# A change to a kernel

A Trainium2 kernel in raw Bass. Each change is traced through the code before it is run; then its result is given, and at the end why.

## The inputs

The reference program's inputs, by name, type and shape:

~~~text
x: float32 [8, 256, 128]
ctx_1024: float32 [8, 512, 128]
mask_1x1xSxS2_ik0: int32 [1, 1, 256, 512]
mask_Bx1x1xS2_if1: int32 [8, 1, 1, 512]
L0_xattn_wq: float32 [128, 128]
L0_xattn_bq: float32 [128]
L0_xattn_wk: float32 [128, 128]
L0_xattn_bk: float32 [128]
L0_xattn_wv: float32 [128, 128]
L0_xattn_bv: float32 [128]
L0_xattn_wo: float32 [128, 128]
L0_xattn_bo: float32 [128]
L0_ffn_W_in: float32 [128, 512]
L0_ffn_b_in: float32 [512]
L0_ffn_W_out: float32 [512, 128]
L0_ffn_b_out: float32 [128]
L1_xattn_wq: float32 [128, 128]
L1_xattn_bq: float32 [128]
L1_xattn_wk: float32 [128, 128]
L1_xattn_bk: float32 [128]
L1_xattn_wv: float32 [128, 128]
L1_xattn_bv: float32 [128]
L1_xattn_wo: float32 [128, 128]
L1_xattn_bo: float32 [128]
L1_ffn_gate_w: float32 [128, 8]
L1_ffn_gate_b: float32 [8]
L1_ffn_w1: float32 [8, 128, 512]
L1_ffn_b1: float32 [8, 512]
L1_ffn_w2: float32 [8, 512, 128]
L1_ffn_b2: float32 [8, 128]
L1_ffn_ws1: float32 [128, 512]
L1_ffn_bs1: float32 [512]
L1_ffn_ws2: float32 [512, 128]
L1_ffn_bs2: float32 [128]
L2_xattn_Wq_w: float32 [128, 128]
L2_xattn_Wq_b: float32 [128]
L2_xattn_Wk_w: float32 [128, 128]
L2_xattn_Wk_b: float32 [128]
L2_xattn_Wv_w: float32 [128, 128]
L2_xattn_Wv_b: float32 [128]
L2_xattn_Wo_w: float32 [128, 128]
L2_xattn_Wo_b: float32 [128]
L2_ffn_ln1_scale: float32 [128]
L2_ffn_ln1_shift: float32 [128]
L2_ffn_wq: float32 [128, 128]
L2_ffn_wk: float32 [128, 128]
L2_ffn_wv: float32 [128, 128]
L2_ffn_wo: float32 [128, 128]
L2_ffn_bo: float32 [128]
L2_ffn_ln2_scale: float32 [128]
L2_ffn_ln2_shift: float32 [128]
L2_ffn_gate_w: float32 [128, 8]
L2_ffn_w1: float32 [8, 128, 256]
L2_ffn_w2: float32 [8, 128, 256]
L2_ffn_w3: float32 [8, 256, 128]
L3_xattn_Wv: float32 [8, 8]
L3_xattn_Wk: float32 [8, 8]
L3_xattn_Wq: float32 [8, 8]
L3_xattn_Wo: float32 [128, 128]
L3_xattn_bo: float32 [128]
L3_ffn_Wr: float32 [8, 128]
L3_ffn_br: float32 [8]
L3_ffn_W1: float32 [8, 512, 128]
L3_ffn_b1: float32 [8, 512]
L3_ffn_W2: float32 [8, 128, 512]
L3_ffn_b2: float32 [8, 128]
L3_ffn_ln_w: float32 [128]
L3_ffn_ln_b: float32 [128]
~~~

## The kernel

This version passes the check below. Parts that the changes do not touch are left out, as marked.

~~~python
from contextlib import ExitStack
import concourse.bass as bass
from concourse import mybir
F32 = mybir.dt.float32
F32R = mybir.dt.float32r
BF16 = mybir.dt.bfloat16
I32 = mybir.dt.int32
U32 = mybir.dt.uint32
ALU = mybir.AluOpType
ACT = mybir.ActivationFunctionType
AX = mybir.AxisListType
B, S, D, SK = 8, 256, 128, 512
H, DH = 16, 8
NT = B * S // 128
QT = S // 128
HG = 4
STRIP = 32
K_ROWS = (1, 1 + 2 * DH, 1 + DH)
Q_ROWS = (1, 1 + DH, 1 + 2 * DH)
MAX_ROW = 1 + 3 * DH
MASK_ROWS = (0, MAX_ROW + 3)
NG = H // HG
TB = 4
NBLK = NT // TB
E = 8
MASKED = -float(2 ** 100)
ROUND = 1.5 * 2 ** 23
A8, A16 = 127.0, 32767.0
# ... lines 29 to 40 left out
BIASED = ("A0", "A1", "A2")
PHASES = ["A0", "F0", "A1", "F1", "A2", "AS", "F2", "A3", "F3"]
def att_counts(ph):
    nkt = ATT[ph]["nk"] // 128
    stats = 2 if ph == "A2" else 1
    return dict(
# ... lines 47 to 51 left out
        rstd_done=stats, mask_conv=1 if ph == "A3" else 0,
# ... lines 53 to 76 left out
        for ph in PHASES:
# ... lines 78 to 82 left out
    def start(self, name, ph):
        return self.base[ph].get(name, 0)
    def at(self, name, ph, b, k=0):
        b = b.b if isinstance(b, Batch) else b
        return self.base[ph].get(name, 0) + b * self.per[ph][name] + (k + 1)
class Batch:
    def __init__(self, off):
        self.b, self.half, self.parity = off, off // 2, off % 2
    def __add__(self, n):
        return Batch(self.b + n)
class Links:
    def __init__(self, eng, sem):
        self.eng, self.sem, self.n = eng, sem, 0
    def __call__(self, ins):
        self.until(self.mark(ins))
    def mark(self, ins):
        self.n += 1
        ins.then_inc(self.sem, 1)
        return self.n
    def until(self, mark):
        self.eng.wait_ge(self.sem, mark)
# ... lines 104 to 106 left out
def build(nc, t, out):
    cnt = Counts()
    with ExitStack() as ctx:
        def sb(name, shape, dt=F32):
            return ctx.enter_context(nc.sbuf_tensor(name, shape, dt))
        def sem(name):
            return ctx.enter_context(nc.semaphore(name))
        sig = {n: sem(n) for n in cnt.names}
        x_tok = sb("x_tok", [128, NT, D])
# ... lines 116 to 121 left out
        q_lo = sb("q_lo", [128, S], F32R)
        kf = sb("kf", [128, SK])
        k_hi = sb("k_hi", [128, SK], F32R)
        k_lo = sb("k_lo", [128, SK], F32R)
# ... lines 126 to 128 left out
        vaug = [sb(f"vaug{p}", [128, 4, H, 32]) for p in range(2)]
        prob = sb("prob", [128, 2, HG, 4 * S])
# ... lines 131 to 137 left out
        junk = sb("junk", [128, 3, SK], BF16)
# ... lines 139 to 148 left out
        w_ffn = sb("w_ffn", [128, 9 * 1024])
# ... lines 150 to 156 left out
        ident = sb("ident", [128, 128])
        ident_b = sb("ident_b", [128, 128], BF16)
        ident_r = sb("ident_r", [128, 128], F32R)
        ones_row = sb("ones_row", [1, SK])
        fixed = sb("fixed", [1, 2, 128])
        iota_e = sb("iota_e", [128, E])
        w_att = {a: sb(f"w_{a}", [128, 4, 128]) for a in ("A0", "A1", "A3")}
# ... lines 164 to 182 left out
        w2 = sb("w2", [128, 2, TB])
        eq = sb("eq", [128, 2, TB, E])
        comb = sb("comb", [128, TB, E + 1])
        combT = kf[0:E + 1, :]
# ... lines 187 to 193 stand in the diff
        awo = sb("awo", [128, 2, 4])
        svec = sb("svec", [128, 8])
        boutb = sb("boutb", [128, D])
        ps_s = [ctx.enter_context(nc.psum_tensor(f"ps_s{i}", [128, 512], F32)) for i in range(3)]
        ps_t = [ctx.enter_context(nc.psum_tensor(f"ps_t{i}", [128, 512], F32)) for i in range(3)]
        ps_h = [*ps_t, ps_s[2]]
        ps_av = ctx.enter_context(nc.psum_tensor("ps_av", [128, 512], F32))
        ps_m = ctx.enter_context(nc.psum_tensor("ps_m", [128, 512], F32))
        scratch = {n: nc.dram_tensor(f"{n}_parts", (2, H * STRIP, w), F32).ap() for n, w in (("q", S), ("k", SK))}
        ctx_in = [sem(f"ctx_in{p}") for p in range(2)]
# ... lines 204 to 210 stand in the diff
        mask_in = sem("mask_in")
        loaded_first = sem("loaded_first")
        bv_widened = sem("bv_widened")
        bias_made = sem("bias_made")
        loaded = sem("loaded")
        bd_loaded = sem("bd_loaded")
        watt_in = {a: sem(f"watt_in_{a}") for a in ("A2", "AS")}
        w_in = {ph: sem(f"w_in_{ph}") for ph in ("F0", "F1", "F2", "F3")}
# ... lines 219 to 226 stand in the diff
        bias_scaled = sem("bias_scaled")
        x_loaded = sem("x_loaded")
        stored = sem("stored")
        ATTS = [p for p in PHASES if p in ATT]
        def loads_until(ph, bt):
            return 16 * 2 * (ATTS.index(ph) * (B // 2) + bt.half + 1)
        def saved(ph, bt):
            return 16 * 3 * (ATTS.index(ph) * (B // 2) + bt.half + 1)
        def context_in(ph, bt):
            n = sum(a != "AS" for a in ATTS[:ATTS.index(ph)])
            return 16 * (n * (B // 2) + bt.half + 1)
        def wait(eng, name, value):
            if not (isinstance(value, int) and value <= 0):
                eng.wait_ge(sig[name], value)
# ... lines 241 to 265 left out
        def later(bt, g, n):
            return bt + (g + n) // NG, (g + n) % NG
        def turns(ph):
            return (E + 1, 3) if ph == "F1" else (E, 2)
        def first_weights(ph, e):
            if ph == "F2":
                return w_ffn[:, 0:4096].rearrange("p (t e f) -> p t e f", t=2, e=E)[:, :, e, :]
            return w_ffn[:, 512 * e:512 * (e + 1)].rearrange("p (t f) -> p t f", t=2)
        def halves(buf):
            return buf.rearrange("p (t f) -> p t f", t=2)
        def kt_of(ph, k):
            if ATT[ph]["nk"] == SK:
                return k
            return k // 2 if k % 2 == 0 else None
# ... lines 280 to 300 stand in the diff
                for i, w in enumerate(("ln1_scale", "ln1_shift", "ln2_scale", "ln2_shift")):
                    sp.dma_start(ln_cols[:, i:i + 1], t[w].rearrange("(d o) -> d o", o=1)).then_inc(loaded, 16)
                for i, w in enumerate(("F1_gate", "F2_gate", "F3_gate")):
                    sp.dma_start(gate[:, i, :], t[w]).then_inc(loaded, 16)
                for i, w in enumerate(("F1_gate_b", "F3_gate_b")):
                    sp.dma_start(gate_bb[:, i, :], t[w].rearrange("(o e) -> o e", o=1).to_broadcast([128, E])).then_inc(loaded, 16)
                for i, w in enumerate(("ln_w", "ln_b")):
                    sp.dma_start(lnw[:, i, :], t[w].rearrange("(o e) -> o e", o=1).to_broadcast([128, D])).then_inc(loaded, 16)
                sp.dma_start(boutb[:, :], t["F0_b2"].rearrange("(o e) -> o e", o=1).to_broadcast([128, D])).then_inc(loaded, 16)
                sp.dma_start(mask_q[:, :, :].bitcast(I32), t["mask_q"].rearrange("(c p) k -> p c k", p=128)).then_inc(loaded, 16)
                sp.dma_start(mask_T_i, t["mask_T"].rearrange("(c p) q -> p c q", p=128)).then_inc(loaded, 16)
                for i, w in enumerate("qkv"):
                    for h in range(H):
                        sp.dma_start(w_att["A3"][DH * h:DH * h + DH, i, DH * h:DH * h + DH], t[f"A3_{w}"]).then_inc(bd_loaded, 16)
            def load_ffn(ph, part):
                done = w_in[ph]
                if ph == "F0":
                    sp.dma_start(w_ffn[:, 0:512], t["F0_w1"]).then_inc(done, 16)
                    sp.dma_start(w_ffn[:, 512:1024].rearrange("p (c d) -> p c d", c=4), t["F0_w2"].rearrange("(c p) d -> p c d", p=128)).then_inc(done, 16)
                    sp.dma_start(b1c[:, 0:4], t["F0_b1"]).then_inc(done, 16)
                    return
                if part == 0:
                    wait(sp, "y_ready", cnt.start("y_ready", ph))
                    wait(sp, "h_done", cnt.start("h_done", ph))
                own = range(2 * part, 2 * part + 2)
                if ph in ("F1", "F3"):
                    ne = 9 if ph == "F1" else 8
                    sp.dma_start(w_ffn[:, 1024 * part:1024 * (part + 1)].rearrange("p (e f) -> p e f", e=2),
                                 t[f"{ph}_w1"][2 * part:2 * part + 2].rearrange("e d f -> d e f")).then_inc(done, 16)
                    for e in own:
                        sp.dma_start(w_ffn[:, 512 * (ne + e):512 * (ne + e + 1)].rearrange("p (c d) -> p c d", c=4), t[f"{ph}_w2"][e].rearrange("(c p) d -> p c d", p=128)).then_inc(done, 16)
                    if part == 0:
                        sp.dma_start(b1c[:, 0:32], t[f"{ph}_b1"]).then_inc(done, 16)
                        sp.dma_start(b2r[0:E, :], t[f"{ph}_b2"]).then_inc(done, 16)
                if ph == "F1" and part == 3:
                    sp.dma_start(w_ffn[:, 4096:4608], t["F1_ws1"]).then_inc(done, 16)
                    sp.dma_start(w_ffn[:, 512 * 17:512 * 18].rearrange("p (c d) -> p c d", c=4), t["F1_ws2"].rearrange("(c p) d -> p c d", p=128)).then_inc(done, 16)
                    sp.dma_start(b1c[:, 32:36], t["F1_bs1"]).then_inc(done, 16)
                    sp.dma_start(b2r[E:E + 1, :], t["F1_bs2"].rearrange("(o d) -> o d", o=1)).then_inc(done, 16)
                if ph == "F2":
                    if part < 2:
                        w = ("F2_w1", "F2_w2")[part]
                        sp.dma_start(w_ffn[:, 2048 * part:2048 * (part + 1)].rearrange("p (e f) -> p e f", e=E), t[w].rearrange("e d f -> d e f")).then_inc(done, 16)
                    for e in own:
                        sp.dma_start(w_ffn[:, 4096 + 256 * e:4096 + 256 * (e + 1)].rearrange("p (c d) -> p c d", c=2), t["F2_w3"][e].rearrange("(c p) d -> p c d", p=128)).then_inc(done, 16)
            def load_context(ph, bt):
                if ph == "AS":
                    return
                p = bt.parity
                sp.dma_start(ctxT[:, p, :], t["ctxT"][bass.ds(bt.b, 1)].rearrange("o d k -> d (o k)")).then_inc(ctx_in[p], 16)
                if ph == "A3":
                    sp.dma_start(mrow_i[:, :], t["mask_k"][bass.ds(bt.b, 1)].to_broadcast([H, SK])).then_inc(mask_in, 16)
# ... lines 353 to 369 left out
            def save_mask(bt):
                p = bt.parity
                wait(sp, "mask_conv", cnt.at("mask_conv", "A3", bt))
                for r in MASK_ROWS:
                    sp.dma_start(scratch["k"][p].rearrange("(h r) w -> h r w", h=H)[:, r, :], mrow[:, p, :]).then_inc(mask_saved[p], 16)
            def load_strips(ph, bt):
# ... lines 376 to 380 left out
                for g in range(NG):
                    sp.dma_start(kst[p][:, g, 0:nk].bitcast(F32), scratch["k"][p][128 * g:128 * (g + 1), 0:nk]).then_inc(stacked[p][g], 16)
                    sp.dma_start(qst[p][:, g, :].bitcast(F32), scratch["q"][p][128 * g:128 * (g + 1), :]).then_inc(stacked[p][g], 16)
            def first_contexts(ph):
                load_context(ph, Batch(0))
                if ph == "A3":
                    wait(sp, "mask_conv", cnt.at("mask_conv", ph, 0))
                load_context(ph, Batch(1))
            def next_context(ph, bt):
                wait(sp, "v_ready", cnt.at("v_ready", ph, bt + -2))
# ... lines 391 to 411 stand in the diff
                    wait(sp, "st_ready", cnt.start("st_ready", ph))
                    save_k(ph, Batch(0))
                    save_q(ph, Batch(0))
                    load_strips(ph, Batch(0))
                    next_context(ph, Batch(2))
                    if ph == "A3":
                        save_mask(Batch(1))
                    save_k(ph, Batch(1))
                    save_q(ph, Batch(1))
                    load_strips(ph, Batch(1))
# ... lines 422 to 442 left out
            for blk in range(NBLK):
                sp.wait_ge(sig["x_new"], cnt.at("x_new", "F3", blk))
                sp.dma_start(out_tiles[:, bass.ds(blk * TB, TB), :], x_tok[:, bass.ds(blk * TB, TB), :]).then_inc(stored, 16)
            sp.wait_ge(stored, 16 * NBLK)
        @block.gpsimd
        def _(pool):
# ... lines 449 to 455 left out
            pool.memset(w_att["A3"][:, 0:3, :], 0.0).then_inc(rows_made, 1)
# ... lines 457 to 469 left out
            pool.memset(comb[:, :, E:E + 1], 1.0).then_inc(setup_pool, 1)
            def power(ph, b, k, first, n):
                pool.wait_ge(sig["var_done"], cnt.at("var_done", ph, b, k))
                pool.tensor_tensor(rstd[:, bass.ds(first, n)], veps[:, bass.ds(first, n)], neg_half[:, 0:n], ALU.pow)\
                    .then_inc(sig["rstd_done"], 1)
# ... lines 475 to 477 left out
            def prepare_masks(bt):
# ... lines 479 to 481 left out
                pool.tensor_scalar(mrow[:, bt.parity, :], mrow_i[:, :], 0.0, MASKED / 2, ALU.is_equal, ALU.mult).then_inc(sig["mask_conv"], 1)
            def saved_last(saves, ph, bt):
                if bt.b:
                    pool.wait_ge(saves[1 - bt.parity], saved(ph, bt + -1))
                elif ph != "A0":
                    pool.wait_ge(saves[1], saved(ATTS[ATTS.index(ph) - 1], Batch(B - 1)))
            def split_k(ph, bt):
# ... lines 489 to 493 left out
                pool.tensor_tensor(k_lo[:, 0:nk], kf[:, 0:nk], k_hi[:, 0:nk].bitcast(F32), ALU.subtract).then_inc(sig["k_lo_done"], 1)
            def split_q(ph, bt):
# ... lines 496 to 499 left out
                pool.tensor_tensor(q_lo[:, :], qf[:, :], q_hi[:, :].bitcast(F32), ALU.subtract).then_inc(sig["q_lo_done"], 1)
            def split_maxima(ph, bt, g):
                buf = g % 2
                neg, rest = (m[:, buf, :].rearrange("p (q j) -> p q j", q=QT) for m in (mx, mrest))
                part = [mpart[:, buf, :, MAX_ROW + c:MAX_ROW + c + STRIP * (HG - 1) + 1:STRIP] for c in range(3)]
                pool.wait_ge(sig["max_done"], cnt.at("max_done", ph, bt, 8 * g + 7))
                wait(pool, "mt_ready", cnt.at("mt_ready", ph, bt, g) - 2)
                link(pool.tensor_copy(part[0], neg))
                link(pool.tensor_tensor(rest, neg, part[0], ALU.subtract))
                link(pool.tensor_copy(part[1], rest))
# ... lines 510 to 516 stand in the diff
                    ins = pool.tensor_scalar(xn[:, q, :], src[:, n, :], means[:, n:n + 1], rstd[:, n:n + 1], ALU.subtract, ALU.mult)
                ins.then_inc(sig["xn_done"], 1)
            def normalise_inner(ph, bt):
                pool.wait_ge(sig["rstd_done"], cnt.at("rstd_done", ph, bt, 0))
                for q in range(QT):
                    n = bt.b * QT + q
                    ins = pool.tensor_scalar(y_tok[:, n, :], x_tok[:, n, :], means[:, n:n + 1], rstd[:, n:n + 1], ALU.subtract, ALU.mult)
                ins.then_inc(sig["inner_done"], 1)
            def add_bias(ph, bt):
                dst = (y_tok if ph == "AS" else x_tok)[:, bt.b * QT:(bt.b + 1) * QT, :]
                wait(pool, "bias_ready", cnt.at("bias_ready", ph, 0))
                wait(pool, "xn_done", cnt.at("xn_done", ph, bt))
                pool.tensor_tensor(dst, dst, bo_bc[:, ATTS.index(ph) % 2:ATTS.index(ph) % 2 + 1, :].to_broadcast([128, QT, D]), ALU.add)\
                    .then_inc(sig["bias_in"], 1)
            def attention(ph):
                b0, b1 = Batch(0), Batch(1)
                if ph != "AS":
                    if ph == "A3":
                        prepare_masks(b0)
                    normalise_batch(ph, b0)
# ... lines 537 to 542 stand in the diff
                        split_maxima(ph, b0, g)
                def result_power(bt):
                    power(ph, bt, 0, bt.b * QT, QT)
                    if ph in ("A0", "A2"):
                        normalise_inner(ph, bt)
                def body(bt, first, last):
                    nph, nbt = following(ph, bt, 2)
                    for g in range(NG):
# ... lines 551 to 580 left out
            def experts(ph):
                ne, turn = turns(ph)
                def low_weights(blk, e):
                    wh, wl = w_parts[e % turn]
                    pool.wait_ge(sig["wh_done"], cnt.at("wh_done", ph, blk, e))
                    pool.tensor_tensor(halves(wl), first_weights(ph, e), halves(wh.bitcast(F32)), ALU.subtract).then_inc(sig["wl_done"], 1)
                def low_tokens(blk):
                    pool.wait_ge(sig["fxt_read"], cnt.at("fxt_read", ph, blk))
                    pool.tensor_tensor(x_lo[:, :], xfT[:, :], x_hi[:, :].bitcast(F32), ALU.subtract).then_inc(sig["xl_done"], 1)
# ... lines 590 to 598 left out
                pool.wait_ge(w_in[ph], W_PARTS[ph] * 16)
                for e in range(turn):
                    low_weights(0, e)
                low_tokens(0)
# ... lines 603 to 614 stand in the diff
                elif ph == "F0":
                    for i in range(2):
                        pool.wait_ge(max_given, i + 1)
                        pool.partition_all_reduce(aall[:, i:i + 1], amx[:, i:i + 1], 128, bass.bass_isa.ReduceOp.absmax).then_inc(max_all, 1)
                    for blk in range(NBLK):
# ... lines 620 to 623 left out
        def _(act):
            def exponentials(ph, bt, g, n):
# ... lines 626 to 631 left out
                nc.scalar.activation(row[:, S * kt:S * kt + w], ps_t[TURN[unit(ph, g, n) % 8]][:, 0:w], ACT.Exp).then_inc(sig["exp_done"], 1)
            def misc(what, ph, bt):
                nk = ATT[ph]["nk"]
                if what == "XT":
# ... lines 636 to 638 left out
                    if ph == "AS":
                        nc.scalar.activation(xnT[:, :], ps_m[:, 0:S], ACT.Identity, bias=ln_cols[:, 1:2],
                                             scale=ln_cols[:, 0:1]).then_inc(sig["xt_read"], 1)
                    else:
                        nc.scalar.activation(xnT[:, :], ps_m[:, 0:S], ACT.Copy).then_inc(sig["xt_read"], 1)
                elif what == "Q":
                    wait(act, "q_ready", cnt.at("q_ready", ph, bt))
                    wait(act, "q_lo_done", cnt.at("q_lo_done", ph, bt) - 1)
                    nc.scalar.activation(qf[:, :], ps_m[:, 0:S], ACT.Identity, bias=b_att[ph][:, 0:1],
                                         scale=ATT[ph]["scale"]).then_inc(sig["q_read"], 1)
                elif what == "K":
                    wait(act, "k_ready", cnt.at("k_ready", ph, bt))
                    wait(act, "k_lo_done", cnt.at("k_lo_done", ph, bt) - 1)
# ... lines 652 to 657 stand in the diff
                elif what == "ONT":
                    wait(act, "ont_ready", cnt.at("ont_ready", ph, bt))
                    wait(act, "o_ready", cnt.at("o_ready", ph, bt) - 1)
                    nc.scalar.activation(o_nT[:, :], ps_m[:, 0:S], ACT.Copy).then_inc(sig["ont_read"], 1)
            def read_values(ph, bt, g):
# ... lines 663 to 665 left out
                nc.scalar.activation(avs[:, g, :], ps_av[:, 0:S], ACT.Copy).then_inc(sig["av_read"], 1)
            def maxima_T(ph, bt, g):
                wait(act, "mt_ready", cnt.at("mt_ready", ph, bt, g))
                nc.scalar.activation(qmx[:, g % 2, :], ps_m[:, 0:S], ACT.Copy).then_inc(sig["mt_read"], 1)
            def attention(ph):
                b0 = Batch(0)
                if ph != "AS":
                    if ph in BIASED:
                        wait(act, "bias_in", cnt.start("bias_in", ph))
# ... lines 675 to 680 stand in the diff
                    vph, vbt = following(ph, bt, 1)
                    table = slots(nph or ph)
                    for g in range(NG):
                        nxt = unit_after(ph, bt, last, g, 1)
# ... lines 685 to 717 left out
            def quantised_ffn():
# ... lines 719 to 722 left out
                def body(blk):
                    for c in range(4):
                        wait(act, "h_ready", cnt.at("h_ready", ph, blk, c))
                        nc.scalar.activation(hid[:, c, bass.ds(blk * 512, 512)], ps_h[c][:, :],
                                             ACT.Gelu, bias=b1c[:, c:c + 1], scale=svec[:, c:c + 1]).then_inc(sig["h_done"], 1)
                for blk in range(NBLK):
                    body(blk)
            def experts(ph):
                ne, turn = turns(ph)
                def high_weights(e):
                    nc.scalar.activation(halves(w_parts[e % turn][0]), first_weights(ph, e), ACT.Copy).then_inc(sig["wh_done"], 1)
# ... lines 734 to 752 left out
                act.wait_ge(w_in[ph], W_PARTS[ph] * 16)
# ... lines 754 to 759 left out
            act.wait_ge(loaded_first, 16 * N_FIRST)
            act.wait_ge(setup_pool, 1)
# ... lines 762 to 772 left out
        def _(pe):
# ... lines 774 to 789 left out
            def scores_T(ph, bt, g, n, c):
# ... lines 791 to 799 left out
                dst = bank[:, S * c:S * (c + 1) - seen(ph, kt)]
                mm = pe.matmul(dst, kst[p][strip, g, kt * 128:(kt + 1) * 128], qmx[strip, g % 2, seen(ph, kt):],
                               start=mask in (None, "keys") or mask == "causal" and c == 0, stop=mask in (None, "keys") or mask == "full" and c == 1)
                if mask == "causal" and c == 1:
                    mm = pe.matmul(bank[:, :].rearrange("p (c s) -> p c s", c=2)[:, :, 0:128], ident_b[:, :],
                                   caus_T[:, 0:1, 0:128].to_broadcast([128, 2, 128]), start=False, stop=True)
                if c == 1:
                    mm.then_inc(sig["st_ready"], 1)
            def full_mask(ph, bt, g, n):
                turn, kp = unit(ph, g, n) % 8, n // HG
                wait(pe, "exp_done", cnt.at("exp_done", ph, bt, unit(ph, g, n)) - BACK[turn])
                pe.matmul(ps_t[TURN[turn]][:, :].rearrange("p (c s) -> p c s", c=2), ident_b[:, :], mask_T[:, 2 * kp:2 * kp + 2, :],
                          start=True, stop=False)
# ... lines 813 to 818 stand in the diff
                wait(pe, "exp_done", cnt.at("exp_done", ph, bt, unit(ph, g, HG * (kt // 2) + HG - 1)))
                buf = g % 2
                for j in range(HG):
                    mm = pe.matmul(ps_av[32 * j:32 * j + 32, q0:S], vaug[p][:, kt, HG * g + j, :],
                                   prob[:, buf, j, S * kt:S * (kt + 1) - q0], start=(kt == 0), stop=(kt == nkt - 1))
                mm.then_inc(sig["av_ready"], 1)
            def maxima_T(ph, bt, g):
                take_misc("mt_read", cnt.at("mt_read", ph, bt, g))
                wait(pe, "msplit", cnt.at("msplit", ph, bt, g))
                pe.matmul(ps_m[:, 0:S], ident_r[:, :], qst[bt.parity][:, g, :], start=True, stop=False)
                for q in range(QT):
                    mm = pe.matmul(ps_m[:, 128 * q:128 * (q + 1)], mpart[:, g % 2, q, :], ident_b[:, :], start=False, stop=q == QT - 1)
                mm.then_inc(sig["mt_ready"], 1)
            def output_bias(ph):
                take_misc("bias_ready", cnt.at("bias_ready", ph, 0))
                mm = pe.matmul(ps_m[:, 0:D], ones_row[:, 0:128], bo_att[ph][:, :], start=True, stop=ph not in BIASED)
                if ph in BIASED:
                    pe.wait_ge(bv_widened, BIASED.index(ph) + 1)
                    mm = pe.matmul(ps_m[:, 0:D], bv_wide[:, :], w_att[ph][:, 3, :], start=False, stop=True)
                mm.then_inc(bias_made, 1)
            def misc(what, ph, bt):
                nk, p = ATT[ph]["nk"], bt.parity
                w = w_att[ph]
                if what == "XT":
                    take_misc("xt_read", cnt.at("xt_read", ph, bt))
                    wait(pe, "xn_done", cnt.at("xn_done", ph, bt))
                    for q in range(QT):
                        mm = pe.transpose(ps_m[:, 128 * q:128 * (q + 1)], xn[:, q, :], ident[:, :])
                    mm.then_inc(sig["xt_ready"], 1)
                elif what == "Q":
                    take_misc("q_read", cnt.at("q_read", ph, bt))
                    wait(pe, "xt_read", cnt.at("xt_read", ph, bt))
                    pe.matmul(ps_m[:, 0:S], w[:, 0, :], xnT[:, :], start=True, stop=True).then_inc(sig["q_ready"], 1)
# ... lines 852 to 859 left out
                elif what == "V":
                    take_misc("v_read", cnt.at("v_read", ph, bt))
                    for kt in range(nk // 128):
                        src = (xnT if ph == "AS" else ctxT[:, p, :])
                        mm = pe.matmul(ps_m[:, 128 * kt:128 * (kt + 1)], src[:, 128 * kt:128 * (kt + 1)], w[:, 2, :],
                                       start=True, stop=True)
                    mm.then_inc(sig["v_ready"], 1)
                elif what in ("AVT0", "AVT1"):
                    q = int(what[-1])
                    take_misc("on_done", cnt.at("on_done", ph, bt, q))
                    wait(pe, "av_read", cnt.at("av_read", ph, bt, NG - 1))
                    for g in range(NG):
                        mm = pe.transpose(ps_m[:, 128 * g:128 * (g + 1)], avs[:, g, 128 * q:128 * (q + 1)], ident[:, :])
                    mm.then_inc(sig["avt_ready"], 1)
                elif what == "ONT":
                    take_misc("ont_read", cnt.at("ont_read", ph, bt))
                    wait(pe, "on_done", cnt.at("on_done", ph, bt, 1))
                    for q in range(QT):
                        mm = pe.transpose(ps_m[:, 128 * q:128 * (q + 1)], o_n[:, q, :], ident[:, :])
                    mm.then_inc(sig["ont_ready"], 1)
                elif what == "O":
                    take_misc("x_new", cnt.at("x_new", ph, bt))
                    wait(pe, "ont_read", cnt.at("ont_read", ph, bt))
                    for q in range(QT):
                        dst = ps_m[:, 128 * q:128 * (q + 1)]
                        mm = pe.matmul(dst, o_nT[:, 128 * q:128 * (q + 1)], w[:, 3, :], start=True, stop=True)
                    mm.then_inc(sig["o_ready"], 1)
            def attention(ph):
# ... lines 888 to 891 left out
                if ph == "A2":
                    for a in watt_in:
                        pe.wait_ge(watt_in[a], 64)
                b0 = Batch(0)
                for what in () if ph == "AS" else ("K", "XT", "Q", "V"):
                    misc(what, ph, b0)
# ... lines 898 to 910 stand in the diff
                    nph, nbt = following(ph, bt, 2)
                    vph, vbt = following(ph, bt, 1)
                    table = slots(nph or ph)
                    for g in range(NG):
# ... lines 915 to 917 left out
                        for k in range(4):
                            kt = kt_of(ph, k)
                            for half in range(2):
                                if ph == "A2" and half == 0:
# ... lines 922 to 953 left out
            def turn_block(ph, blk):
                wait(pe, "xn_done", cnt.at("xn_done", ph, blk))
                for q in range(TB):
                    mm = pe.transpose(ps_m[:, 128 * q:128 * (q + 1)], xf[:, q, :], ident[:, :])
                mm.then_inc(sig["fxt_ready"], 1)
            def quantised_ffn():
# ... lines 960 to 970 left out
                def output(blk, p):
# ... lines 972 to 974 left out
                    for q in range(TB):
                        for c in range(4):
                            mm = pe.matmul(ps_s[p][:, 128 * q:128 * (q + 1)], hq[:, c, 128 * q:128 * (q + 1)],
                                           w_ffn[:, 512 + 128 * c:512 + 128 * (c + 1)], start=(c == 0), stop=(c == 3))
                    mm.then_inc(sig["y_ready"], 1)
                for blk in range(NBLK):
                    output(blk, blk % 2)
            def experts(ph):
# ... lines 983 to 986 left out
                def first_product(blk, e):
                    w_hi, w_lo = w_parts[e % turn]
                    wait(pe, "wl_done", cnt.at("wl_done", ph, blk, e))
                    for n, (w, x) in enumerate(((w_lo, x_hi), (w_hi, x_hi), (w_hi, x_lo))):
                        if e == 0 and n == 2:
                            wait(pe, "xl_done", cnt.at("xl_done", ph, blk))
                        for c in range(4):
# ... lines 994 to 996 left out
                            mm = pe.matmul(ps_h[c][:, :], w[:, 128 * c:128 * (c + 1)], x[:, :], start=(n == 0), stop=(n == 2))
                            if n == 2:
                                mm.then_inc(sig["h_ready"], 1)
                def second_product(blk, n, e):
# ... lines 1001 to 1008 left out
                    for q in range(TB):
                        dst = ps_s[n % 2][:, 128 * q:128 * (q + 1)]
                        if bias:
                            mm = pe.matmul(dst, combT[:, 128 * q:128 * (q + 1)] if ph == "F1" else combT[0:E, 128 * q:128 * (q + 1)],
                                           b2r[:, :] if ph == "F1" else b2r[0:E, :], start=True, stop=e is None)
                        for c in range(nc_h if e is not None else 0):
                            w2c = w_ffn[:, w2_at + 128 * (nc_h * e + c):w2_at + 128 * (nc_h * e + c + 1)]
                            mm = pe.matmul(dst, h[:, c, 128 * q:128 * (q + 1)], w2c,
                                           start=(c == 0 and not bias), stop=(c == nc_h - 1))
                    mm.then_inc(sig["y_ready"], 1)
                def body(blk, last):
# ... lines 1020 to 1022 left out
                    for q in range(TB):
                        mm = pe.matmul(ps_av[:, E * q:E * (q + 1)], xfT[:, 128 * q:128 * (q + 1)], gate[:, gi, :], start=True, stop=True)
                    mm.then_inc(sig["lg_ready"], 1)
                    for e in range(ne):
                        if e + 1 < ne:
                            first_product(blk, e + 1)
                        if e == 5 and ph != "F2":
                            wait(pe, "comb_done", cnt.at("comb_done", ph, blk))
                            for q in range(TB):
                                mm = pe.transpose(ps_av[0:E + 1, 128 * q:128 * (q + 1)], comb[:, q, :], ident[:, :])
                            mm.then_inc(sig["ct_ready"], 1)
# ... lines 1034 to 1038 left out
                pe.wait_ge(w_in[ph], W_PARTS[ph] * 16)
# ... lines 1040 to 1045 left out
            pe.matmul(ps_t[1][:, :], fixed[:, 1, :], ones_row[:, :], start=True, stop=True).then_inc(rows_made, 1)
            pe.wait_ge(setup_pool, 1)
            pe.wait_ge(loaded_first, 16 * N_FIRST)
            for ph in PHASES:
                if ph == "A3":
                    pe.wait_ge(bd_loaded, 16 * 3 * H)
# ... lines 1052 to 1059 left out
        def _(dve):
# ... lines 1061 to 1074 left out
            def keep_statistics(first, n):
                link.until(since["aggregate"])
                dve.tensor_scalar(veps[:, bass.ds(first, n)], mv[:, 0:n, 1], EPS, None, ALU.add)
                dve.tensor_copy(means[:, bass.ds(first, n)], mv[:, 0:n, 0]).then_inc(sig["var_done"], 1)
            def all_statistics(srcs, first):
                statistics(0, srcs)
                statistics(1, srcs)
                keep_statistics(first, len(srcs))
# ... lines 1083 to 1087 left out
            def result_statistics(ph, bt, step):
# ... lines 1089 to 1093 left out
                    statistics(0, tiles_y if ph == "AS" else tiles)
# ... lines 1095 to 1098 left out
                elif step == 3 and ph in ("A0", "A2"):
                    wait(dve, "inner_done", cnt.at("inner_done", ph, bt))
                    if ph == "A0":
                        since["inner"] = link.mark(dve.tensor_reduce(amx_b[:, bt.b:bt.b + 1], y_tok[:, first:first + QT, :], AX.XY, ALU.max,
                                                                     apply_absolute_value=True))
# ... lines 1104 to 1109 left out
            def output_bias(ph):
# ... lines 1111 to 1113 left out
                dve.tensor_copy(bo_bc[:, n % 2, :], ps_m[:, 0:D]).then_inc(sig["bias_ready"], B)
            def maximum(ph, bt, g, i):
# ... lines 1116 to 1122 left out
                if mask in (None, "keys"):
                    dve.tensor_reduce(mx[:, buf, i:i + 1], src, AX.X, ALU.max, negate=True).then_inc(sig["max_done"], 1)
# ... lines 1125 to 1128 left out
            def misc(what, ph, bt):
                if what in ("AVT0", "AVT1"):
                    q = int(what[-1])
                    wait(dve, "avt_ready", cnt.at("avt_ready", ph, bt, q))
                    src = ps_m[:, :].rearrange("p (h r) -> p h r", h=H)
                    link(dve.reciprocal(rsum[:, :].rearrange("p (h o) -> p h o", o=1), src[:, :, DH:DH + 1]))
                    dve.tensor_tensor(o_n[:, q, :].rearrange("p (h d) -> p h d", h=H), src[:, :, 0:DH],
                                      rsum[:, :].rearrange("p (h o) -> p h o", o=1).to_broadcast([128, H, DH]), ALU.mult)\
                       .then_inc(sig["on_done"], 1)
                elif what == "O":
                    wait(dve, "o_ready", cnt.at("o_ready", ph, bt))
                    wait(dve, "bias_in", cnt.at("bias_in", ph, bt))
# ... lines 1141 to 1158 stand in the diff
                link(dve.tensor_scalar(awo[:, 1, :], awo[:, 1, :], A8, None, ALU.mult))
                link(dve.tensor_tensor(w2v, w2v, awo[:, 1, :].rearrange("p (c o) -> p c o", o=1).to_broadcast([128, 4, D]), ALU.mult))
                link(dve.tensor_scalar(w2w, w2w, ROUND, ROUND, ALU.add, ALU.subtract))
                link(dve.tensor_scalar(w2w, w2w, -A8 - 1.0, A8, ALU.max, ALU.min))
                link(dve.tensor_scalar(awo[:, 0, :], awo[:, 0, :], 1.0 / A8, None, ALU.mult))
                link(dve.tensor_tensor(w2v, w2v, awo[:, 0, :].rearrange("p (c o) -> p c o", o=1).to_broadcast([128, 4, D]), ALU.mult))
                link(dve.memset(amx[:, :], 0.0))
            def convert_rest():
                dve.wait_ge(loaded, 16 * N_LOADED)
                for a in ("A1", "A2"):
                    dve.tensor_scalar(b_att[a][:, 0:1], b_att[a][:, 0:1], ATT[a]["scale"], None, ALU.mult).then_inc(bias_scaled, 1)
                dve.tensor_scalar(mask_q[:, :, :], mask_q[:, :, :].bitcast(I32), 0.0, MASKED, ALU.is_equal, ALU.mult)
                link(dve.tensor_scalar(mask_T[:, :, :], mask_T_i, 0.0, MASKED, ALU.is_equal, ALU.mult))
            def attention(ph):
                b0 = Batch(0)
                wait(dve, "x_new", cnt.start("x_new", ph))
                wait(dve, "rstd_done", cnt.start("rstd_done", ph))
# ... lines 1176 to 1212 left out
            def quantised_ffn():
# ... lines 1214 to 1225 left out
                dve.tensor_scalar(svec[:, 0:4], svec[:, 0:4], svec[:, 5:6], None, ALU.mult).then_inc(svec_done, 1)
                def quantise_x(blk):
                    wait(dve, "fxt_ready", cnt.at("fxt_ready", ph, blk) - 1)
                    rounded(xf[:, :, :], y_tok[:, bass.ds(blk * TB, TB), :], svec[:, 4:5]).then_inc(sig["xn_done"], 1)
# ... lines 1230 to 1243 left out
                def quantise_h(blk, p):
                    hq = w_ffn[:, 1024 + 2048 * p:1024 + 2048 * (p + 1)].rearrange("p (c s) -> p c s", c=4)
                    wait(dve, "y_ready", cnt.at("y_ready", ph, blk) - 2)
                    rounded(hq, hid[:, :, bass.ds(blk * 512, 512)], svec[:, 4:5]).then_inc(sig["hq_done"], 1)
                def add(blk, p):
# ... lines 1249 to 1254 left out
                    dve.tensor_tensor(dst, dst, acc[:, :, :], ALU.add).then_inc(sig["x_new"], 1)
# ... lines 1256 to 1262 left out
            def experts(ph):
# ... lines 1264 to 1273 left out
                def gates(blk):
# ... lines 1275 to 1286 left out
                    dve.tensor_tensor(dlt[:, :], top[:, :, 1], top[:, :, 0], ALU.subtract).then_inc(sig["lg_read"], 1)
# ... lines 1288 to 1298 left out
                    dve.tensor_tensor(comb[:, :, 0:E], eq[:, 0, :, :], eq[:, 1, :, :], ALU.add).then_inc(sig["comb_done"], 1)
                    wait(dve, "comb_done", cnt.at("comb_done", ph, blk))
                def gated(blk, e):
                    h = prob[:, e % 2, :, :].rearrange("p j s -> p (j s)")[:, 0:2048].rearrange("p (c s) -> p c s", c=4)
                    wait(dve, "h_ready", cnt.at("h_ready", ph, blk, 4 * e + 3))
                    for c in range(2):
                        wait(dve, "h_done", cnt.at("h_done", ph, blk, 2 * e + c))
                        dve.tensor_tensor(h[:, c, :], ps_h[2 + c][:, :], h[:, 2 + c, :], ALU.mult).then_inc(sig["g_done"], 1)
# ... lines 1307 to 1322 left out
                def result(blk, n_last):
# ... lines 1324 to 1328 left out
                    if ph == "F3":
# ... lines 1330 to 1333 left out
                        dve.tensor_scalar(vepsb[:, :], mvb[:, :, 1], 1e-12, None, ALU.add).then_inc(sig["var2_done"], 1)
# ... lines 1335 to 1340 left out
                    dve.tensor_tensor(dst, dst, acc[:, :, :], ALU.add).then_inc(sig["x_new"], 1)
# ... lines 1342 to 1344 left out
                def body(blk, last):
# ... lines 1346 to 1348 left out
                    for e in range(ne):
                        if ph == "F2" and e + 1 < ne:
                            gated(blk, e + 1)
                        if e == 5 and ph != "F2":
                            wait(dve, "ct_ready", cnt.at("ct_ready", ph, blk))
                            dve.tensor_copy(combT[:, :], ps_av[0:E + 1, :]).then_inc(sig["ct_read"], 1)
# ... lines 1355 to 1360 left out
                wait(dve, "x_new", cnt.start("x_new", ph))
                wait(dve, "rstd_done", cnt.start("rstd_done", ph))
                norm(0)
                for blk in range(NBLK - 1):
# ... lines 1365 to 1385 stand in the diff
                elif ph == "F0":
                    quantised_ffn()
                else:
# ... lines 1389 to 1418 left out
    for ph, pre in (("A0", "L0_xattn_w{}"), ("A1", "L1_xattn_w{}"), ("A2", "L2_xattn_W{}_w")):
        for w in "qkvo":
            t[f"{ph}_{w}"] = c(a[pre.format(w)].T)
    for ph, pre in (("A0", "L0_xattn_b{}"), ("A1", "L1_xattn_b{}"), ("A2", "L2_xattn_W{}_b")):
# ... lines 1423 to 1438 left out
~~~

## The check

Each version is built for the chip and then run in the instruction-level simulator with its race detector on. The run must end, and the outputs must be finite and agree with the reference within bounds. A version can fail by a data race, a semaphore race, a deadlock, NaN or inf, wrong values, a read of memory that it has not written, or a refusal by the build. The simulator fills memory that was never written with NaN and refuses most reads of bytes that still belong to an earlier tile.

## Change 1, to the kernel above

~~~diff
--- before.py
+++ after.py
@@ -187,7 +187,9 @@
         b1c = sb("b1c", [128, 9 * 4])
         b2r = sb("b2r", [E + 1, D])
         lnw = sb("lnw", [128, 2, D])
+        rows_k, rows_q = prob[:, 1, 3, 0:SK], prob[:, 1, 3, SK:SK + S]
         amx = sb("amx", [128, 8])
+        aw1 = sb("aw1", [128, 2, 4])
         amx_b = sb("amx_b", [128, B])
         aall = sb("aall", [128, 8])
         awq = w_ffn[:, 5120:5632]
@@ -204,7 +206,7 @@
         q_saved = [sem(f"q_saved{p}") for p in range(2)]
         k_saved = [sem(f"k_saved{p}") for p in range(2)]
         stacked = [[sem(f"stacked{p}_{g}") for g in range(NG)] for p in range(2)]
-        strips_filled = sem("strips_filled")
+        strips_filled = [sem(f"strips_filled{p}") for p in range(2)]
         rows_made = sem("rows_made")
         rows_filled = sem("rows_filled")
         mask_saved = [sem(f"mask_saved{p}") for p in range(2)]
@@ -219,8 +221,11 @@
         setup_pool = sem("setup_pool")
         pool_chain = sem("pool_chain")
         dve_chain = sem("dve_chain")
-        col_absmax = sem("col_absmax")
-        w_cols = sem("w_cols")
+        w1_across = sem("w1_across")
+        w1_rounded = sem("w1_rounded")
+        w1_turned = sem("w1_turned")
+        w1_back = sem("w1_back")
+        vaug_set = sem("vaug_set")
         max_given = sem("max_given")
         max_all = sem("max_all")
         svec_done = sem("svec_done")
@@ -280,21 +285,21 @@
         block = ctx.enter_context(nc.Block())
         @block.sync
         def _(sp):
-            sp.dma_start(x_tok[:, :, :], t["x"].rearrange("b (q p) d -> p (b q) d", p=128)).then_inc(x_loaded, 16)
+            x_tiles = t["x"].rearrange("b (q p) d -> p (b q) d", p=128)
             def load_attention(a, done):
                 for i, w in enumerate("qkvo"):
-                    if a in ("A0", "A1") or a == "A3" and w == "o":
+                    if a == "A0" and w != "k" or a == "A1" or a == "A3" and w == "o":
                         sp.dma_start(w_att[a][:, i, :], t[f"{a}_{w}"]).then_inc(done, 16)
                 if a in BIASED:
                     for i, w in enumerate("qkv"):
                         sp.dma_start(b_att[a][:, i:i + 1], t[f"{a}_b{w}"].rearrange("(d o) -> d o", o=1)).then_inc(done, 16)
                 sp.dma_start(bo_att[a][:, :], t[f"{a}_bo"].rearrange("(o d) -> o d", o=1)).then_inc(done, 16)
-            load_attention("A0", loaded_first)
-            sp.wait_ge(rows_filled, 2)
-            for p in range(2):
-                for n, fill, w in (("q", q_lo, S), ("k", k_lo, SK)):
-                    rest = scratch[n][p].rearrange("(g r) w -> r g w", g=NG)
-                    sp.dma_start(rest, fill[:, 0:w].bitcast(F32).rearrange("r (o w) -> r o w", o=1).to_broadcast([128, NG, w])).then_inc(strips_filled, 16)
+            def fill_rows(p):
+                for n, fill, w in (("q", rows_q, S), ("k", rows_k, SK)):
+                    rest = scratch[n][p].rearrange("(h r) w -> r h w", h=H)
+                    for r0, r1 in ((0, 1), (MAX_ROW, STRIP)):
+                        sp.dma_start(rest[r0:r1], fill[r0:r1, :].rearrange("r (o w) -> r o w", o=1).to_broadcast([r1 - r0, H, w]))\
+                          .then_inc(strips_filled[p], 16)
             def load_rest():
                 for a in ("A1", "A2", "AS", "A3"):
                     load_attention(a, loaded)
@@ -391,21 +396,31 @@
                 if ph == "A3":
                     wait(sp, "mask_conv", cnt.at("mask_conv", ph, bt + -1))
                 load_context(ph, bt)
+            sp.dma_start(w_att["A0"][:, 1, :], t["A0_k"]).then_inc(loaded_first, 16)
+            load_context("A0", Batch(0))
+            sp.dma_start(x_tok[:, 0:TB, :], x_tiles[:, 0:TB, :]).then_inc(x_loaded, 16)
+            load_attention("A0", loaded_first)
+            sp.wait_ge(rows_filled, 2)
+            fill_rows(0)
+            load_ffn("F0", 0)
+            sp.dma_start(x_tok[:, TB:NT, :], x_tiles[:, TB:NT, :]).then_inc(x_loaded, 16)
+            load_context("A0", Batch(1))
+            fill_rows(1)
             for ph in PHASES:
                 if ph not in ATT:
                     continue
                 if ph != "AS":
                     if ph != "A0":
                         wait(sp, "v_ready", cnt.start("v_ready", ph))
-                    first_contexts(ph)
+                        first_contexts(ph)
                     if ph in ("A1", "A2"):
                         wait(sp, "o_ready", cnt.start("o_ready", ph))
                         a = {"A1": "A2", "A2": "AS"}[ph]
                         for i, w in enumerate("qkvo"):
                             sp.dma_start(w_att[a][:, i, :], t[f"{a}_{w}"]).then_inc(watt_in[a], 16)
                     if ph == "A0":
-                        load_ffn("F0", 0)
-                        sp.wait_ge(strips_filled, 16 * 4)
+                        for p in range(2):
+                            sp.wait_ge(strips_filled[p], 16 * 4)
                     if ph == "A3":
                         wait(sp, "max_done", cnt.start("max_done", ph))
                         save_mask(Batch(0))
@@ -510,7 +525,10 @@
                 pool.tensor_tensor(part[2], rest, part[1], ALU.subtract).then_inc(sig["msplit"], 1)
             def normalise_batch(ph, bt):
                 src = y_tok if ph == "AS" else x_tok
-                wait(pool, "rstd_done", cnt.start("rstd_done", ph) if ph != "AS" else cnt.at("rstd_done", "A2", bt, 1))
+                if ph == "AS":
+                    wait(pool, "rstd_done", cnt.at("rstd_done", "A2", bt, 1))
+                else:
+                    wait(pool, "rstd_done", bt.b // 2 + 1 if ph == "A0" else cnt.start("rstd_done", ph))
                 wait(pool, "xt_ready", cnt.at("xt_ready", ph, bt) - 1)
                 for q in range(QT):
                     n = bt.b * QT + q
@@ -537,6 +555,8 @@
                     split_k(ph, b0)
                     split_q(ph, b0)
                     normalise_batch(ph, b1)
+                    if ph == "A0":
+                        set_values(1)
                     if ph == "A3":
                         prepare_masks(b1)
                     for g in range(2):
@@ -603,12 +623,17 @@
                 for blk in range(NBLK - 1):
                     body(blk, False)
                 body(NBLK - 1, True)
-            for blk in range(NBLK):
+            def first_power(blk):
                 pool.wait_ge(sig["var_done"], blk + 1)
                 pool.tensor_tensor(rstd[:, TB * blk:TB * (blk + 1)], veps[:, TB * blk:TB * (blk + 1)], neg_half[:, :], ALU.pow)\
                     .then_inc(sig["rstd_done"], 1)
-            pool.wait_ge(w_in["F0"], 48)
-            pool.partition_all_reduce(awq[:, :], w_ffn[:, 0:512], 128, bass.bass_isa.ReduceOp.absmax).then_inc(col_absmax, 1)
+            def set_values(p):
+                link(pool.memset(vaug[p][:, :, :, :], 0.0))
+                pool.memset(vaug[p][:, :, :, DH:DH + 1], 1.0).then_inc(vaug_set, 1)
+            first_power(0)
+            set_values(0)
+            for blk in range(1, NBLK):
+                first_power(blk)
             for ph in PHASES:
                 if ph in ATT:
                     attention(ph)
@@ -652,6 +677,8 @@
                     nc.scalar.activation(kf[:, 0:nk], ps_m[:, 0:nk], ACT.Identity, bias=b_att[ph][:, 1:2]).then_inc(sig["k_read"], 1)
                 elif what == "V":
                     wait(act, "v_ready", cnt.at("v_ready", ph, bt))
+                    if ph == "A0" and bt.b < 2:
+                        act.wait_ge(vaug_set, bt.b + 1)
                     nkt = nk // 128
                     nc.scalar.activation(vaug[bt.parity][:, 0:nkt, :, 0:DH], ps_m[:, 0:nk].rearrange("p (k h d) -> p k h d", k=nkt, h=H),
                                          ACT.Copy).then_inc(sig["v_read"], 1)
@@ -675,6 +702,9 @@
                         nc.scalar.activation(bv_wide[:, :], ident[:, :], ACT.Identity, bias=b_att[ph][:, 2:3], scale=0.0).then_inc(bv_widened, 1)
                     for what in ("K", "XT", "Q", "V"):
                         misc(what, ph, b0)
+                    if ph == "A0":
+                        act.wait_ge(w1_turned, 1)
+                        nc.scalar.activation(w_ffn[:, 0:512], ps_av[:, :], ACT.Copy).then_inc(w1_back, 1)
                     maxima_T(ph, b0, 0)
                 def body(bt, first, last):
                     nph, nbt = following(ph, bt, 2)
@@ -813,6 +843,8 @@
             def values(ph, bt, g, kt):
                 p, nkt, q0 = bt.parity, ATT[ph]["nk"] // 128, seen(ph, kt)
                 if kt == 0:
+                    if (ph, bt.b, g) == ("A0", 0, 0):
+                        pe.wait_ge(w1_back, 1)
                     wait(pe, "av_read", cnt.at("av_read", ph, bt, g) - 1)
                     if g == 0:
                         wait(pe, "v_read", cnt.at("v_read", ph, bt))
@@ -898,13 +930,18 @@
                 for a in {"A2": ("A2", "AS"), "AS": ()}.get(ph, (ph,)):
                     output_bias(a)
                 if ph == "A0":
-                    pe.wait_ge(col_absmax, 1)
+                    pe.wait_ge(w_in["F0"], 48)
                     for c in range(4):
-                        mm = pe.matmul(ps_av[:, c:c + 1], awq[0:1, 128 * c:128 * (c + 1)], ones_row[:, 0:1], start=True, stop=True)
-                    mm.then_inc(w_cols, 1)
+                        mm = pe.transpose(ps_av[:, 128 * c:128 * (c + 1)], w_ffn[:, 128 * c:128 * (c + 1)], ident[:, :])
+                    mm.then_inc(w1_across, 1)
                 for g in range(0 if ph == "AS" else 2):
                     for i in range(8):
                         scores(ph, b0, g, i)
+                        if ph == "A0" and (g, i) == (0, 2):
+                            pe.wait_ge(w1_rounded, 1)
+                            for c in range(4):
+                                mm = pe.transpose(ps_av[:, 128 * c:128 * (c + 1)], awq[:, 128 * c:128 * (c + 1)], ident[:, :])
+                            mm.then_inc(w1_turned, 1)
                         if (g, i) == (1, 4):
                             maxima_T(ph, b0, 0)
                 def body(bt, first, last):
@@ -1141,18 +1178,19 @@
                     dst = (y_tok if ph == "AS" else x_tok)[:, bass.ds(bt.b * QT, QT), :]
                     dve.tensor_tensor(dst, ps_m[:, 0:S].rearrange("p (q d) -> p q d", q=QT), dst, ALU.add).then_inc(sig["x_new"], 1)
             def quantise_weights():
-                w1, w2w = w_ffn[:, 0:512], w_ffn[:, 512:1024]
+                w2w = w_ffn[:, 512:1024]
                 w2v = w2w.rearrange("p (c d) -> p c d", c=4)
                 dve.wait_ge(w_in["F0"], 48)
-                dve.wait_ge(col_absmax, 1)
-                dve.wait_ge(w_cols, 1)
-                link(dve.tensor_scalar(svec[:, 0:4], ps_av[:, 0:4], 1e-8, 1.0 / A8, ALU.max, ALU.mult))
-                link(dve.tensor_scalar(awq[:, :], awq[:, :], 1e-8, None, ALU.max))
-                link(dve.reciprocal(awq[:, :], awq[:, :]))
-                link(dve.tensor_scalar(awq[:, :], awq[:, :], A8, None, ALU.mult))
-                link(dve.tensor_tensor(w1, w1, awq[:, :], ALU.mult))
-                link(dve.tensor_scalar(w1, w1, ROUND, ROUND, ALU.add, ALU.subtract))
-                link(dve.tensor_scalar(w1, w1, -A8 - 1.0, A8, ALU.max, ALU.min))
+                dve.wait_ge(w1_across, 1)
+                w1_t, awq_t = (w.rearrange("p (c d) -> p c d", c=4) for w in (ps_av[:, :], awq))
+                link(dve.tensor_reduce(aw1[:, 0, :], w1_t, AX.X, ALU.max, apply_absolute_value=True))
+                link(dve.tensor_scalar(aw1[:, 0, :], aw1[:, 0, :], 1e-8, None, ALU.max))
+                link(dve.reciprocal(aw1[:, 1, :], aw1[:, 0, :]))
+                link(dve.tensor_scalar(aw1[:, 1, :], aw1[:, 1, :], A8, None, ALU.mult))
+                dve.tensor_scalar(svec[:, 0:4], aw1[:, 0, :], 1.0 / A8, None, ALU.mult)
+                link(dve.tensor_tensor(awq_t, w1_t, aw1[:, 1, :].rearrange("p (c o) -> p c o", o=1).to_broadcast([128, 4, D]), ALU.mult))
+                link(dve.tensor_scalar(awq, awq, ROUND, ROUND, ALU.add, ALU.subtract))
+                dve.tensor_scalar(awq, awq, -A8 - 1.0, A8, ALU.max, ALU.min).then_inc(w1_rounded, 1)
                 link(dve.tensor_reduce(awo[:, 0, :], w2v, AX.X, ALU.max, apply_absolute_value=True))
                 link(dve.tensor_scalar(awo[:, 0, :], awo[:, 0, :], 1e-8, None, ALU.max))
                 link(dve.reciprocal(awo[:, 1, :], awo[:, 0, :]))
@@ -1365,21 +1403,19 @@
                     body(blk, False)
                 body(NBLK - 1, True)
             dve.wait_ge(rows_made, 2)
-            dve.tensor_copy(q_lo[:, :], ps_t[0][:, 0:S]).then_inc(rows_filled, 1)
-            dve.tensor_copy(k_lo[:, :], ps_t[1][:, :]).then_inc(rows_filled, 1)
+            dve.tensor_copy(rows_q, ps_t[0][:, 0:S]).then_inc(rows_filled, 1)
+            dve.tensor_copy(rows_k, ps_t[1][:, :]).then_inc(rows_filled, 1)
             dve.wait_ge(x_loaded, 16)
-            for blk in range(NBLK):
-                all_statistics([x_tok[:, TB * blk + q, :] for q in range(TB)], blk * TB)
-            for p in range(2):
-                link(dve.memset(vaug[p][:, :, :, :], 0.0))
-                link(dve.memset(vaug[p][:, :, :, DH:DH + 1], 1.0))
-            dve.memset(junk[:, :, :], 0.0)
+            all_statistics([x_tok[:, q, :] for q in range(TB)], 0)
             dve.wait_ge(loaded_first, 16 * N_FIRST)
             dve.tensor_scalar(b_att["A0"][:, 0:1], b_att["A0"][:, 0:1], ATT["A0"]["scale"], None, ALU.mult).then_inc(bias_scaled, 1)
-            dve.wait_ge(setup_pool, 1)
             for name, n in cnt.credit.items():
                 if name not in ("var_done", "rstd_done"):
                     dve.sem_inc(sig[name], n)
+            dve.wait_ge(x_loaded, 32)
+            for blk in range(1, NBLK):
+                all_statistics([x_tok[:, TB * blk + q, :] for q in range(TB)], blk * TB)
+            dve.wait_ge(setup_pool, 1)
             for ph in PHASES:
                 if ph in ATT:
                     attention(ph)
~~~

### Trace

1. Hunks in order.
- Allocations: `rows_k`/`rows_q` alias `prob[:, 1, 3, 0:768]`; `aw1` is new (32 bytes per partition); `strips_filled` becomes two semaphores; the w1 and `vaug_set` semaphores are new.
- SP: the x load is split into `x_tok[:, 0:TB]` and `x_tok[:, TB:NT]`, both on `x_loaded`. A0_k and context 0 go first, `fill_rows(p)` writes only row 0 and rows 25 to 31 of each strip, and F0 weights and context 1 move up.
- Pool: the A0 `rstd_done` wait changes, `set_values` fills `vaug`, and the absmax all-reduce goes.
- ACT: a `vaug_set` wait, and a copy of `ps_av` back to `w_ffn[:, 0:512]`.
- PE: transposes of w1 into `ps_av` and back, with waits `w1_rounded` and `w1_back`.
- DVE: `quantise_weights` works on the transposed w1; rows go to `prob`; statistics are split; the `junk` memset goes; the credits come earlier.

2. Do the narrowed fills leave scratch rows unwritten? `K_ROWS` is 1, 17, 9 and `Q_ROWS` is 1, 9, 17, each DH=8 rows, so saves cover 1 to 24. Fills cover 0 and `MAX_ROW`=25 to 31. All 32 are covered. Each p gets 2 names × 2 ranges = 4 DMAs, 64 increments, and SP waits `16 * 4` on each before any save. The source partitions 0 and 25:32 match the destination's r. This closes.

3. Is `prob[:, 1, 3]` overwritten by an exponential while a fill DMA reads it? An exponential needs scores from strips that SP loads after both `strips_filled` waits. SK+S=768 fits the 1024 columns. DVE increments `rows_filled` on the copies themselves, so the DMAs read finished data.

4. Does `loaded_first` still total the same? A0_k separately, then q, v, o, three biases and `bo`: still eight. DVE, ACT and PE wait for `16 * N_FIRST`, the total of an unchanged set. The expression `a == "A0" and w != "k" or ...` loads q, v, o. Closed.

5. The split x load. SP issues:
`sp.dma_start(x_tok[:, 0:TB, :], ...).then_inc(x_loaded, 16)`, then the `load_attention` DMAs, `sp.wait_ge(rows_filled, 2)`, `fill_rows(0)`, `load_ffn("F0", 0)`, and `sp.dma_start(x_tok[:, TB:NT, :], ...).then_inc(x_loaded, 16)`.
DVE runs: wait `rows_made` 2, two row copies with `rows_filled`, then `dve.wait_ge(x_loaded, 16)` and statistics on tiles 0 to 3.
Question: is the first x DMA known complete before the second one is issued? SP's only wait between them is `rows_filled`, and DVE raises that before its own `x_loaded` wait. The copies depend on `rows_made`, whose printed increments are a Pool memset and a PE matmul on constants. Nothing on this path depends on `x_loaded`.
So both DMAs may be in flight on one semaphore. Possible values: 12 engines of the first and 4 of the second give 16, and the wait passes while shares of the first have not landed. The Trainium skill, "DMA: Bandwidth & Descriptors", states that completion is not FIFO per issuing engine and warns of exactly this with two in-flight DMAs sharing a semaphore. The intervening DMAs on the same queue do not order it, as SP waits on none of them before it issues the second.

6. Does any later wait repair it? `dve.wait_ge(x_loaded, 32)` covers the total, but it comes after `all_statistics` has read tiles 0 to 3 behind the 16. The other waits of the kernel show a contrast: `mask_in` has a `mask_conv` wait between two loads, and `w_in["F0"]` is waited only at 48. The 16 here is a partial wait with two outstanding producers. The suspicion stands.

7. Pool. `first_power(0)`, `set_values(0)`, powers 1 to 3, then attention. `normalise_batch` for A0 waits `bt.b // 2 + 1`: batch 0 gives 1, batch 3 gives 2, batch 7 gives 4. Tiles of batch 7 are 14 and 15, in block 3, so 4 is right. Deadlock on `var_done`? DVE raises 2 to 4 after `x_loaded` 32, which SP reaches without needing Pool beyond the row setup. Closed.

8. `vaug`. Pool links the zero memset before the ones memset, which increments `vaug_set`. ACT waits 1 for batch 0 and 2 for batch 1 before writing columns 0:DH; PE reads after `v_read`. Only V columns are rewritten later. Closed.

9. Weights. PE waits for w_in 48, transposes w1 into `ps_av` (512 fp32, one bank), and increments `w1_across` on the last. DVE reads the bank, and its product into `awq` is linked before `w1_rounded`. PE then overwrites `ps_av` after that wait, ACT reads after `w1_turned`, and PE's first `values` waits `w1_back`. PE, DVE and ACT therefore take turns on the bank. Column 128c+p lands on partition p, matching `svec[:, c]`, so scales agree. `w_ffn[:, 0:512]` is written by ACT after PE's transposes read it.

10. Can PE at scores (0, 2) hang on `w1_rounded`? In `quantise_weights` DVE needs only `w1_across` from PE, raised earlier, provided `quantise_weights` precedes the g=0 maxima; that call is in left-out lines. ACT's wait for `w1_turned` precedes `maxima_T`, and PE raises it before its own. No printed cycle.

11. The earlier credits: `sem_inc` follows linked statistics, and PE and ACT keep their own `setup_pool` waits. The removed `junk` memset matters only if `junk` is read before written; its uses are left out.

12. Weighing. The weight path, `vaug` and the fills close on printed waits. The x split leaves a wait for 16 that increments of either DMA can meet, on every build of this program, and it sits before any output. The forecast is a semaphore race on `x_loaded`, with the stale read of tiles 0 to 3 as its data side.

Verdict before the run: it fails with a semaphore race (chance of passing: 14 in 100).

### Result

The version failed with a semaphore race.

~~~text
SemaphoreRace: SP (I-70) increments semaphore 197:x_loaded from 16 to 32 and is not ordered after DVE (I-24361)'s wait for it >= 16, which can be met by SP (I-54) (incremented it to 16) and also by this update: on hardware the wait may pass after either.
~~~

## Trying a fix

Step 5 found it: SP's I-54 loads `x_tok[:, 0:TB]`, its I-70 loads `x_tok[:, TB:NT]`, and both raise 197:x_loaded, so DVE's wait I-24361 for 16 can count either. Each load needs its own semaphore; an SP wait would serialise the loads.

~~~diff
--- before.py
+++ after.py
@@ -232,4 +232,5 @@
         bias_scaled = sem("bias_scaled")
         x_loaded = sem("x_loaded")
+        x_rest = sem("x_rest")
         stored = sem("stored")
         ATTS = [p for p in PHASES if p in ATT]
@@ -404,5 +405,5 @@
             fill_rows(0)
             load_ffn("F0", 0)
-            sp.dma_start(x_tok[:, TB:NT, :], x_tiles[:, TB:NT, :]).then_inc(x_loaded, 16)
+            sp.dma_start(x_tok[:, TB:NT, :], x_tiles[:, TB:NT, :]).then_inc(x_rest, 16)
             load_context("A0", Batch(1))
             fill_rows(1)
@@ -1413,5 +1414,5 @@
                 if name not in ("var_done", "rstd_done"):
                     dve.sem_inc(sig[name], n)
-            dve.wait_ge(x_loaded, 32)
+            dve.wait_ge(x_rest, 16)
             for blk in range(1, NBLK):
                 all_statistics([x_tok[:, TB * blk + q, :] for q in range(TB)], blk * TB)
~~~

Only the first load can now meet the wait for `x_loaded` at 16, and only the second the wait for `x_rest` at 16, so both waits cover exactly the tiles read behind them. One semaphore is added; index 197 for `x_loaded` suggests room below 256. The remaining risk is a fault that the race hid, such as a use of `junk` or a credit order in left-out lines. The printed counts otherwise agree, so a pass is likely. Chance of passing: 83 in 100.

The patched version passed the check.

The pass confirms separate semaphores as the cure: each wait for 16 is now the full count of one load. It does not confirm behaviour on a chip, where the patched version was not run. No order is added, and the split and the overlap of the loads remain; the price is one semaphore. The forecast's fear for `junk` and the credits rested on left-out lines, and the check met no fault there.

## Why change 1 failed

An increment that can stand in for one that a wait counted is safe only if ordered after the wait or after the increments it counted; the second load's could, and was ordered after neither. Before the change, one x DMA made 16 the full count. The Trainium skill's DMA page reports stale reads on trn2 when loads in flight share a semaphore, so on a chip `all_statistics` on tiles 0 to 3 could read old bytes.

The trace in hindsight. The forecast of the trace was right. Step 5 decided it, and step 6 rightly found that the later wait for 32 comes too late.

Steps 2, 4 and 7 hold on their counts: 4 fill DMAs give 64 per `p`, `loaded_first` still has eight A0 loads, and the A0 power waits are 1, 2 and 4 for batches 0, 3 and 7.

Step 10 rested on left-out lines for the place of `quantise_weights`, and step 11 for the uses of `junk`. Step 12 therefore says too much where it has the weight path close on printed waits. The patched version keeps both unchanged, so its pass settles those doubts for the simulator's check only. The runs showed no second fault.

To carry over. When one DMA is split into two that increment the same semaphore, check whether any wait below the full total can run while both are in flight; an issuer's wait between them helps only if it depends on the first DMA's completion or on the consumer having passed its wait.
